# A change to a kernel

A Trainium2 kernel in Tile for eight cores. Each change is traced through the code before it is run; then its result is given, and at the end why.

## The inputs

From the reference program:

~~~python
kernel_name = 'mk_adj_resnorm_d2_adj_r2_654072'
~~~

The reference program's inputs, by name, type and shape, before any split over the cores:

~~~text
x: bfloat16 [64, 128, 64]
adj: bfloat16 [64, 128, 128]
L0_gnn_W1: bfloat16 [150, 64]
L0_gnn_b1: bfloat16 [64]
L0_gnn_W2: bfloat16 [64, 64]
L0_gnn_b2: bfloat16 [64]
L1_gnn_weight: bfloat16 [4, 1, 64, 64]
L1_gnn_bias: bfloat16 [1, 1, 64]
~~~

## The kernel

This version passes the check below.

~~~python
import numpy as np
import ml_dtypes
from concourse import bass, mybir
F32 = mybir.dt.float32
BF = mybir.dt.bfloat16
F16 = mybir.dt.float16
ACT = mybir.ActivationFunctionType
ALU = mybir.AluOpType
AX = mybir.AxisListType
LN2 = float(np.log(2.0))
G = 8
THR = (-1.0, 8.0, 12.0, 16.0, 24.0, 32.0, 1.0e9)
def input_shard_spec():
    c = ("core_a", "core_b", "hbm")
    return {"x": (c, None, None), "adj": (c, None, None)}
def _bf(a):
    return np.asarray(a, np.float32).astype(ml_dtypes.bfloat16)
def _consts():
    ident = np.eye(128, dtype=np.float32)
    i64 = np.zeros((128, 64), np.float32)
    i64[np.arange(128), np.arange(128) % 64] = 1
    tri = (np.arange(128)[:, None] < np.arange(128)[None, :]).astype(np.float32)
    ones = np.ones((128, 128), np.float32)
    row0 = np.zeros((128, 128), np.float32)
    row0[0] = 1
    carg = np.zeros((64, 20, 128), np.float32)
    k = np.arange(150, dtype=np.float64)
    quad = np.zeros((3, 150), np.float32)
    v = np.float32(-0.1 * k * k)
    for r in range(3):
        quad[r] = _bf(v)
        v = np.float32(v - quad[r])
    for q in range(4):
        for i in range(4):
            for blk, col, ks in ((4 * q + i, slice(0, 128), slice(0, 128)), (16 + i, slice(32 * q, 32 * q + 22), slice(128, 150))):
                row = 4 * q + i
                carg[row, blk, col] = -10.0
                carg[16 + row, blk, col] = -10.0
                carg[32 + row, blk, col] = 2.0 * k[ks]
                carg[48:51, blk, col] = quad[:, ks]
    carg = carg.reshape(64, 2560)
    cb = _bf(np.concatenate([ident, i64, tri, ones, row0], 1))
    selg = np.zeros((128, 1024), np.float16)
    for g in range(8):
        selg[g, g * 128:(g + 1) * 128] = 1
    iota = np.tile(np.arange(512, dtype=np.float16), (128, 1))
    ch = np.concatenate([np.eye(128, dtype=np.float16), iota, selg], 1)
    cf = np.zeros((128, 184), np.float32)
    k = np.arange(150, dtype=np.float64)
    e0 = np.exp(-0.1 * k * k)
    cf[:, 0] = e0[:128]
    cf[:22, 1] = e0[128:]
    cf[:, 2] = -LN2
    cf[:, 5:9] = np.arange(128)[:, None] + 128 * np.arange(4)[None]
    cf[:, 9:19] = -0.5
    for t in range(7):
        cf[:, 32 + t * 8:40 + t * 8] = THR[t]
    for t, w in enumerate((4, 4, 8, 8, 32)):
        cf[:, 104 + t * 8:112 + t * 8] = w
        cf[:, 144 + t * 8:152 + t * 8] = 512 >> t
    return cb, _bf(carg), ch, cf
class _Own:
    def __init__(self, pool, suffix):
        self.pool, self.suffix = pool, suffix
    def tile(self, shape, dtype, name):
        return self.pool.tile(shape, dtype, name=name + self.suffix)
def kernel(tc, ins, outs):
    nc = tc.nc
    V, S, P, T, D = nc.vector, nc.scalar, nc.gpsimd, nc.tensor, nc.sync
    cbn, can, chn, cfn = _consts()
    cb_d = nc.inline_tensor(cbn, name="cb_tab")
    ca_d = nc.inline_tensor(can, name="ca_tab")
    ch_d = nc.inline_tensor(chn, name="ch_tab")
    cf_d = nc.inline_tensor(cfn, name="cf_tab")
    with (
        tc.sbuf_pool(name="cst", bufs=1) as cst,
        tc.sbuf_pool(name="wk", bufs=1) as wk,
        tc.sbuf_pool(name="rot", bufs=3) as rot,
        tc.psum_pool(name="big", bufs=2) as pbig,
        tc.psum_pool(name="b0", bufs=1) as bk0,
        tc.psum_pool(name="b1", bufs=1) as bk1,
        tc.psum_pool(name="b2", bufs=1) as bk2,
        tc.psum_pool(name="b3", bufs=1) as bk3,
    ):
        bank = (bk0, bk1, bk2, bk3)
        fl = lambda t: t.rearrange("p a f -> p (a f)")
        mm = lambda o, l, r, st: T.matmul(o, lhsT=l, rhs=r, start=st, stop=False, skip_group_check=True)
        A = wk.tile([128, G, 128], BF, name="A")
        ld = lambda e, a, b: e.dma_start(out=A[:, a:b, :], in_=ins["adj"][a:b].rearrange("g n m -> n g m"))
        CB = cst.tile([128, cbn.shape[1]], BF, name="CB")
        CA = cst.tile([128, 20, 128], BF, name="CA")
        CF = cst.tile([128, cfn.shape[1]], F32, name="CF")
        CH = cst.tile([128, chn.shape[1]], F16, name="CH")
        lca = lambda e, a, b: e.dma_start(out=CA[0:64, a:b, :], in_=ca_d[:, 128 * a:128 * b].rearrange("k (b c) -> k b c", c=128))
        ld(D, 0, 2)
        ld(S, 2, 4)
        D.dma_start(out=CB[:, 0:128], in_=cb_d[:, 0:128])
        lca(D, 0, 8)
        ld(S, 4, 8)
        lca(D, 8, 16)
        D.dma_start(out=CF[:, 32:88], in_=cf_d[:, 32:88])
        D.dma_start(out=CB[:, 192:448], in_=cb_d[:, 192:448])
        D.dma_start(out=CH[:, 128:640], in_=ch_d[:, 128:640])
        lca(D, 16, 20)
        D.dma_start(out=CF[:, 0:32], in_=cf_d[:, 0:32])
        D.dma_start(out=CF[:, 88:184], in_=cf_d[:, 88:184])
        DS = wk.tile([128, 7, 128], BF, name="DS")
        V.memset(DS[:], 0.0)
        V.memset(DS[:, :, 48:51], 1.0)
        P.memset(CA[64:128], 0.0)
        warm = pbig.tile([128, 2, 512], F32, name="warm", tag="big")
        for i in range(11):
            T.matmul(warm[:, i % 2, 0:384], lhsT=DS[:, 6, :], rhs=fl(DS[:, 4:7, :]), start=True, stop=True)
        FI = wk.tile([128, 7, 8], BF, name="FI")
        c8 = wk.tile([128, 8], BF, name="c8")
        V.memset(c8[:], 8.0)
        W1b = cst.tile([128, 2, 128], BF, name="W1b")
        P.memset(W1b[:], 0.0)
        P.dma_start(out=CH[:, 0:128], in_=ch_d[:, 0:128])
        P.dma_start(out=CH[0:8, 640:1664], in_=ch_d[0:8, 640:1664])
        P.dma_start(out=CB[:, 128:192], in_=cb_d[:, 128:192])
        P.dma_start(out=CB[:, 448:], in_=cb_d[:, 448:])
        ident = CB[:, 0:128]
        I64 = CB[:, 128:192]
        tri = CB[:, 192:320]
        ones = CB[:, 320:448]
        row0 = CB[:, 448:576]
        ident16 = CH[:, 0:128]
        iota16 = CH[:, 128:640]
        selg = lambda g: CH[0:8, 640 + 128 * g:768 + 128 * g]
        sq = [wk.tile([128, 16], F32, name=f"sq{c}") for c in range(7)]
        TS = [wk.tile([128, 128], BF, name=f"TS{c}") for c in range(7)]
        pTs = [None] * 7
        def clamp(out, src, E=V):
            E.tensor_scalar(out=out, in0=src, scalar1=-4.0, scalar2=19.0, op0=ALU.max, op1=ALU.min)
        def square(c, E=V):
            d = DS[:, c, 32:48]
            E.tensor_tensor(out=sq[c][:], in0=d, in1=d, op=ALU.mult)
            E.tensor_tensor(out=DS[:, c, 0:16], in0=d, in1=d, op=ALU.mult)
        def low(c, E=V):
            E.tensor_tensor(out=DS[:, c, 16:32], in0=sq[c][:], in1=DS[:, c, 0:16], op=ALU.subtract)
        def turn(c):
            pTs[c] = bank[(0, 1, 2, 3, 1, 2, 3)[c]].tile([128, 128], BF, name=f"pT{c}", tag="b")
            T.transpose(out=pTs[c][:], in_=DS[:, c, :], identity=ident)
        def store(c):
            V.tensor_copy(out=TS[c][:], in_=pTs[c][:])
        top8 = wk.tile([128, G, 8], BF, name="top8")
        A8 = wk.tile([128, G, 128], BF, name="A8")
        mx = lambda g: V.max(out=top8[:, g, :], in_=A[:, g, :])
        mr = lambda g: V.match_replace(out=A8[:, g, :], in_to_replace=top8[:, g, :], in_values=A[:, g, :], imm_value=0.0)
        ctop = lambda c, E=V: clamp(DS[:, c, 32:48].rearrange("p (j g k) -> p g j k", j=2, g=2),
                                    top8[:, 2 * c:2 * c + 2, :].rearrange("p g (j k) -> p g j k", j=2), E)
        NB = 7
        width = [512] * 6 + [384]
        EA = wk.tile([128, NB, 4, 512], BF, name="EA")
        EB = wk.tile([128, NB, 512], BF, name="EB")
        held = {}
        def arg(c, j):
            pa = held[c, j] = pbig.tile([128, 2, 512], F32, name="pa", tag="big")
            for i in range(width[c] // 128):
                for h in range(2):
                    T.matmul(pa[:, h, 128 * i:128 * i + 128], lhsT=CA[:, 4 * (2 * j + h) + i, :], rhs=TS[c][:],
                             start=True, stop=True, skip_group_check=True)
        def ex(c, j):
            n = width[c]
            S.activation(out=EA[:, c, 2 * j:2 * j + 2, 0:n], in_=held[c, j][:, :, 0:n], func=ACT.Exp)
        def arg_tail(cs):
            pb = held[cs] = pbig.tile([128, 2, 512], F32, name="pb", tag="big")
            for u, c in enumerate(cs):
                for i in range(width[c] // 128):
                    T.matmul(pb[:, u, 128 * i:128 * i + 128], lhsT=CA[:, 16 + i, :], rhs=TS[c][:],
                             start=True, stop=True, skip_group_check=True)
        def ex_tail(cs):
            n = max(width[c] for c in cs)
            S.activation(out=EB[:, cs[0]:cs[-1] + 1, 0:n], in_=held[cs][:, 0:len(cs), 0:n], func=ACT.Exp)
        W1a = cst.tile([128, 64], BF, name="W1a")
        D.dma_start(out=W1a[:], in_=ins["L0_gnn_W1"][0:128, :])
        W1c = cst.tile([22, 64], BF, name="W1c")
        D.dma_start(out=W1c[:], in_=ins["L0_gnn_W1"][128:150, :])
        for q in range(4):
            D.dma_start(out=W1b[32 * q:32 * q + 22, q // 2, 64 * (q % 2):64 * (q % 2) + 64], in_=ins["L0_gnn_W1"][128:150, :])
        b1 = cst.tile([128, 1], BF, name="b1")
        b2 = cst.tile([128, 1], BF, name="b2")
        W2 = cst.tile([128, 64], BF, name="W2")
        WL = cst.tile([128, 4, 64], BF, name="WL")
        for h in (0, 64):
            D.dma_start(out=W2[h:h + 64, :], in_=ins["L0_gnn_W2"][:, :])
            D.dma_start(out=b1[h:h + 64, :], in_=ins["L0_gnn_b1"][:].rearrange("(p o) -> p o", o=1))
            D.dma_start(out=b2[h:h + 64, :], in_=ins["L0_gnn_b2"][:].rearrange("(p o) -> p o", o=1))
        b2r = cst.tile([1, 64], BF, name="b2r")
        D.dma_start(out=b2r[:], in_=ins["L0_gnn_b2"][:].rearrange("(o f) -> o f", o=1))
        X = wk.tile([128, G, 64], BF, name="X")
        D.dma_start(out=X[:], in_=ins["x"][:, :, :].rearrange("g n c -> n g c"))
        for h in (0, 64):
            D.dma_start(out=WL[h:h + 64, :, :], in_=ins["L1_gnn_weight"][:, 0, :, :].rearrange("k c o -> c k o"))
        bL = cst.tile([1, 64], BF, name="bL")
        D.dma_start(out=bL[:], in_=ins["L1_gnn_bias"][0, :, :])
        def hidden(c):
            n = width[c]
            pH = held["h", c] = pbig.tile([128, 2, 512], F32, name="pH", tag="big")
            for j in range(2):
                for h in range(2):
                    T.matmul(pH[64 * h:64 * h + 64, j, 0:n], lhsT=W1a[:], rhs=EA[:, c, 2 * j + h, 0:n], start=True, stop=False)
            for j in range(2):
                T.matmul(pH[:, j, 0:n], lhsT=W1b[64 * j:64 * j + 64, j, :], rhs=EB[64 * j:64 * j + 64, c, 0:n], start=False, stop=True)
        def hidden_act(c):
            n = width[c]
            h1 = held["h1", c] = wk.tile([128, 2, 512], BF, name=f"h1_{c}")
            S.activation(out=h1[:, :, 0:n], in_=held["h", c][:, :, 0:n], func=ACT.Softplus, bias=b1f[:])
        def feat(c):
            n = width[c]
            pG = held["g", c] = pbig.tile([128, 2, 512], F32, name="pG", tag="big")
            for j in range(2):
                for h in range(2):
                    T.matmul(pG[64 * j:64 * j + 64, h, 0:n], lhsT=W2[64 * h:64 * h + 64, :], rhs=held["h1", c][64 * h:64 * h + 64, j, 0:n],
                             start=True, stop=True)
        def feat_act(c):
            n = width[c]
            w2 = held["w", c] = wk.tile([128, 2, 512], BF, name=f"w2_{c}")
            S.activation(out=w2[:, :, 0:n], in_=held["g", c][:, :, 0:n], func=ACT.Softplus, bias=b2f[:])
        with tc.manual_schedule(engines={mybir.EngineType.Activation, mybir.EngineType.PE, mybir.EngineType.DVE, mybir.EngineType.Pool}):
            junk = rot.tile([128, 128], BF, name="junk")
            deg = wk.tile([128, G], F32, name="deg")
            for g in range(G):
                S.activation(out=junk[:], in_=A[:, g, :], func=ACT.Sign, accum_out=deg[:, g:g + 1])
            mx(0), mx(1), ctop(0), square(0), mx(2), low(0)
            turn(0)
            mx(3), ctop(1), store(0)
            arg(0, 0)
            ex(0, 0)
            square(1), mx(4), low(1)
            turn(1)
            mx(5), store(1)
            arg(0, 1)
            ex(0, 1)
            ctop(2, P), square(2, P), low(2, P)
            V.tensor_tensor(
                out=FI[:], in0=deg[:].unsqueeze(1).to_broadcast([128, 7, 8]),
                in1=CF[:, 32:88].rearrange("p (t g) -> p t g", t=7), op=ALU.is_gt)
            mx(6)
            dF = wk.tile([128, 6, 8], BF, name="dF")
            V.tensor_tensor(out=dF[:], in0=FI[:, 0:6, :], in1=FI[:, 1:7, :], op=ALU.subtract)
            mx(7)
            ctop(3, P), square(3, P), low(3, P)
            under = wk.tile([128, G, 128], BF, name="under")
            P.tensor_scalar(out=under[:], in0=A[:], scalar1=0.0, scalar2=None, op0=ALU.is_lt)
            pP = bk0.tile([128, 6, 8], F32, name="pP", tag="b")
            mm(pP[:, 1:6, :], tri, dF[:, 1:6, :], True)
            mm(pP[:, 0, :], ones, c8[:], False)
            for g in range(8):
                if g < 7:
                    mm(pP[:, 1:6, g + 1:8], ones, dF[:, 1:6, g:g + 1].to_broadcast([128, 5, 7 - g]), False)
                mm(pP[:, 1:6, :], ones, FI[:, 2:7, g:g + 1].to_broadcast([128, 5, 8]), False)
            mr(0)
            dP = wk.tile([128, 6, 8], F32, name="dP")
            V.tensor_tensor(out=dP[:], in0=pP[:], in1=dF[:], op=ALU.mult)
            arg(1, 0)
            ex(1, 0)
            mr(1)
            pos = wk.tile([128, 8], F32, name="pos")
            V.tensor_reduce(out=pos[:], in_=dP[:].rearrange("p t g -> p g t"), axis=AX.X, op=ALU.add)
            turn(2)
            mr(2)
            sdeg = wk.tile([128, G], F32, name="sdeg")
            arg(1, 1)
            ex(1, 1)
            PG = wk.tile([128, G, 512], BF, name="PG")
            pA = bk0.tile([128, 4, 128], F32, name="pA", tag="b")
            def onehot(g):
                V.tensor_scalar(out=PG[:, g, :], in0=iota16, scalar1=pos[:, g:g + 1], scalar2=None, op0=ALU.is_equal)
            def gather(g):
                for b in range(4):
                    mm(pA[:, b, :], PG[:, g, 128 * b:128 * b + 128], A8[:, g, :], g == 0 and b == 0)
            over = wk.tile([128, 6, 8], BF, name="over")
            P.tensor_scalar(out=over[:, 5, :], in0=deg[:], scalar1=64.0, scalar2=None, op0=ALU.is_gt)
            cw = wk.tile([128, 5, 8], F32, name="cw")
            V.tensor_tensor(out=cw[:], in0=pos[:].unsqueeze(1).to_broadcast([128, 5, 8]),
                            in1=CF[:, 144:184].rearrange("p (t g) -> p t g", t=5), op=ALU.is_lt)
            V.tensor_tensor(out=over[:, 0:5, :], in0=dF[:, 1:6, :], in1=cw[:], op=ALU.is_gt)
            onehot(0), onehot(1), store(2)
            turn(3)
            gather(0)
            onehot(2), mr(3), onehot(3), store(3)
            arg_tail((0, 1))
            ex_tail((0, 1))
            gather(1), gather(2)
            mr(4), onehot(4), mr(5), onehot(5)
            arg(2, 0)
            ex(2, 0)
            gather(3), gather(4)
            mr(6), onehot(6), mr(7), onehot(7)
            pos16 = wk.tile([128, 8], F16, name="pos16")
            V.tensor_copy(out=pos16[:], in_=pos[:])
            arg(2, 1)
            ex(2, 1)
            gather(5), gather(6), gather(7)
            pp = bk2.tile([8, 128], F16, name="pp", tag="b")
            T.transpose(out=pp[:], in_=pos16[:], identity=ident16)
            posT = wk.tile([8, 128], F16, name="posT")
            V.tensor_copy(out=posT[:], in_=pp[:])
            tot = lambda g: V.tensor_reduce(out=sdeg[:, g:g + 1], in_=A[:, g, :], axis=AX.X, op=ALU.add)
            tot(0), tot(1), tot(2)
            arg(3, 0)
            ex(3, 0)
            arg(3, 1)
            ex(3, 1)
            arg_tail((2, 3))
            ex_tail((2, 3))
            W1af = cst.tile([128, 64], F32, name="W1af")
            P.tensor_copy(out=W1af[:], in_=W1a[:])
            W1cf = cst.tile([22, 64], F32, name="W1cf")
            P.tensor_copy(out=W1cf[:], in_=W1c[:])
            W2f = cst.tile([64, 2, 64], F32, name="W2f")
            P.tensor_copy(out=W2f[:], in_=W2[0:64, :].unsqueeze(1).to_broadcast([64, 2, 64]))
            b1f = cst.tile([128, 1], F32, name="b1f")
            P.tensor_copy(out=b1f[:], in_=b1[:])
            onesf = cst.tile([64, 128], F32, name="onesf")
            P.memset(onesf[:], 1.0)
            b2p = cst.tile([1, 64], F32, name="b2p")
            P.tensor_copy(out=b2p[:], in_=b2r[:])
            WD = cst.tile([128, 4, 128], BF, name="WD")
            P.memset(WD[:], 0.0)
            bLr = cst.tile([128, 2, 64], BF, name="bLr")
            P.memset(bLr[:], 0.0)
            rk = wk.tile([128, 4, 8], BF, name="rk")
            for b in range(4):
                V.max(out=rk[:, b, :], in_=pA[:, b, :])
            deep = wk.tile([128, 6, 8], BF, name="deep")
            Aw = wk.tile([128, 128], BF, name="Aw")
            nxt = lambda j: V.max(out=deep[:, j, :], in_=Aw[:])
            drop = lambda j: V.match_replace(out=Aw[:], in_to_replace=deep[:, j, :], in_values=Aw[:], imm_value=0.0)
            V.match_replace(out=Aw[:], in_to_replace=rk[:, 0, :], in_values=pA[:, 0, :], imm_value=0.0)
            clamp(DS[:, 4, 32:48].rearrange("p (b i) -> p b i", b=4), rk[:, :, 0:4])
            clamp(DS[:, 5, 32:48].rearrange("p (q i) -> p q i", q=4)[:, 0:4:3, :], rk[:, 0:2, 4:8])
            nxt(0)
            square(4)
            tot(3)
            drop(0)
            low(4)
            turn(4)
            clamp(DS[:, 5, 36:44], deep[:, 0, :])
            nxt(1)
            square(5)
            tot(4)
            store(4)
            arg(4, 0)
            ex(4, 0)
            drop(1)
            low(5)
            turn(5)
            arg(4, 1)
            ex(4, 1)
            nxt(2)
            tot(5)
            store(5)
            tot(6), tot(7)
            pw = bk2.tile([128, 1], F32, name="pw", tag="b")
            T.matmul(pw[:], lhsT=fl(W2f[:]), rhs=CF[0:64, 2:3], start=True, stop=True)
            pf = bk2.tile([128, 176], F32, name="pf", tag="b")
            for g in range(G):
                mm(pf[:, 48:176], ones, under[:, g, :], g == 0)
            mm(pf[:, 0:48], ones, fl(over[:]), False)
            arg(5, 0)
            ex(5, 0)
            arg(5, 1)
            ex(5, 1)
            arg_tail((4, 5))
            ex_tail((4, 5))
            dv = DS[:, 6, 32:48].rearrange("p (q i) -> p q i", i=4)
            deal = lambda a: clamp(dv[32 * a:32 * a + 32, :, 1:3], deep[0:32, 2 + a, :].rearrange("p (q i) -> p q i", i=2))
            sd1 = wk.tile([128, G], F32, name="sd1")
            P.tensor_scalar(out=sd1[:], in0=sdeg[:], scalar1=1e-37, scalar2=None, op0=ALU.max)
            dinv = wk.tile([128, G], F32, name="dinv")
            P.tensor_tensor(out=dinv[:], in0=sd1[:], in1=CF[:, 9:17], op=ALU.pow)
            gt0 = wk.tile([128, G], F32, name="gt0")
            P.tensor_scalar(out=gt0[:], in0=sdeg[:], scalar1=0.0, scalar2=None, op0=ALU.is_gt)
            P.tensor_tensor(out=dinv[:], in0=dinv[:], in1=gt0[:], op=ALU.mult)
            ndinv = wk.tile([128, G], F32, name="ndinv")
            P.tensor_scalar(out=ndinv[:], in0=dinv[:], scalar1=-1.0, scalar2=None, op0=ALU.mult)
            ez = wk.tile([128, G], F32, name="ez")
            P.tensor_scalar(out=ez[:], in0=sdeg[:], scalar1=0.0, scalar2=None, op0=ALU.is_equal)
            P.tensor_scalar(out=ez[:], in0=ez[:], scalar1=-1.0, scalar2=1.0, op0=ALU.mult, op1=ALU.add)
            dg = wk.tile([128, G, 128], BF, name="dg")
            P.tensor_tensor(out=dg[:], in0=ident.unsqueeze(1).to_broadcast([128, 8, 128]),
                            in1=ez[:].unsqueeze(2).to_broadcast([128, 8, 128]), op=ALU.mult)
            z0 = wk.tile([64, 1], F32, name="z0")
            b2f = cst.tile([128, 1], F32, name="b2f")
            Bn = wk.tile([128, G, 128], BF, name="Bn")
            LT = wk.tile([128, G, 128], BF, name="LT")
            Ln = wk.tile([128, G, 128], BF, name="Ln")
            L2 = wk.tile([128, G, 128], BF, name="L2")
            L3 = wk.tile([128, G, 128], BF, name="L3")
            half = lambda h: range(4 * h, 4 * h + 4)
            def scale(g):
                V.tensor_scalar(out=Bn[:, g, :], in0=A[:, g, :], scalar1=ndinv[:, g:g + 1], scalar2=None, op0=ALU.mult)
            def flip(h, src, name):
                pB = held[name, h] = bank[h].tile([128, 4, 128], BF, name=f"{name}{h}", tag="b")
                for j, g in enumerate(half(h)):
                    T.transpose(out=pB[:, j, :], in_=src[:, g, :], identity=ident)
            def lap(h):
                for j, g in enumerate(half(h)):
                    V.scalar_tensor_tensor(out=LT[:, g, :], in0=held["pB", h][:, j, :], scalar=dinv[:, g:g + 1],
                                           in1=dg[:, g, :], op0=ALU.mult, op1=ALU.add)
            def power(h, src):
                p2 = held["p2", h] = bank[h].tile([128, 4, 128], F32, name=f"p2{h}", tag="b")
                for j, g in enumerate(half(h)):
                    T.matmul(p2[:, j, :], lhsT=Ln[:, g, :], rhs=src[:, g, :], start=True, stop=True, skip_group_check=True)
            def keep(h, dst, name):
                V.tensor_copy(out=dst[:, 4 * h:4 * h + 4, :], in_=held[name, h][:])
            drop(2)
            for a in range(2):
                clamp(dv[64 * a:64 * a + 64, :, 0], deep[0:64, 1, 4 * a:4 * a + 4])
            V.tensor_tensor(out=b2f[:], in0=pw[:], in1=b2[:], op=ALU.add)
            pfs = wk.tile([128, 1], F32, name="pfs")
            V.tensor_reduce(out=pfs[:], in_=pf[:], axis=AX.X, op=ALU.add)
            flag = wk.tile([128, 1], mybir.dt.int32, name="flag")
            V.tensor_scalar(out=flag[:], in0=pfs[:], scalar1=0.5, scalar2=None, op0=ALU.is_gt)
            nf = wk.tile([128, 1], F32, name="nf")
            V.tensor_scalar(out=nf[:], in0=pfs[:], scalar1=0.5, scalar2=None, op0=ALU.is_lt)
            I64n = wk.tile([128, 64], BF, name="I64n")
            V.tensor_scalar(out=I64n[:], in0=I64, scalar1=nf[:], scalar2=None, op0=ALU.mult)
            nxt(3), deal(0)
            drop(3), deal(1)
            nxt(4)
            drop(4), deal(2)
            nxt(5), deal(3)
            posb = wk.tile([128, 1024], F16, name="posb")
            def spread(h):
                pq = bk3.tile([128, 512], F32, name="pq", tag="b")
                for g in range(4):
                    T.matmul(pq[:, 128 * g:128 * g + 128], lhsT=selg(4 * h + g), rhs=posT[:], start=True, stop=True)
                V.tensor_copy(out=posb[:, 512 * h:512 * h + 512], in_=pq[:])
            Sd = wk.tile([128, G, 64], F32, name="Sd")
            P.memset(Sd[:], 1.0 - 128.0 * LN2)
            def dense(i0):
                one = lambda name: bk2.tile([128, 512], F32, name=name, tag="b")
                for c in range(4):
                    clamp(DS[:, c, 32:48].rearrange("p (j g k) -> p g j k", j=2, g=2),
                          A[:, 2 * c:2 * c + 2, bass.ds(i0, 8)].rearrange("p g (j k) -> p g j k", j=2))
                    square(c), low(c)
                    pt = bk2.tile([128, 128], BF, name="ptd", tag="b")
                    T.transpose(out=pt[:], in_=DS[:, c, :], identity=ident)
                    V.tensor_copy(out=TS[c][:], in_=pt[:])
                    for q in range(5):
                        pa = one("pad")
                        for i in range(4):
                            T.matmul(pa[:, 128 * i:128 * i + 128], lhsT=CA[:, 4 * q + i, :], rhs=TS[c][:], start=True, stop=True, skip_group_check=True)
                        S.activation(out=EA[:, c, q, :] if q < 4 else EB[:, c, :], in_=pa[:], func=ACT.Exp)
                    hd = rot.tile([128, 2, 512], BF, name="hd")
                    for j in range(2):
                        ph = one("phd")
                        for h in range(2):
                            T.matmul(ph[64 * h:64 * h + 64, :], lhsT=W1a[:], rhs=EA[:, c, 2 * j + h, :], start=True, stop=False)
                        T.matmul(ph[:], lhsT=W1b[64 * j:64 * j + 64, j, :], rhs=EB[64 * j:64 * j + 64, c, :], start=False, stop=True)
                        S.activation(out=hd[:, j, :], in_=ph[:], func=ACT.Softplus, bias=b1f[:])
                    wd = rot.tile([128, 2, 512], BF, name="wd")
                    for h in range(2):
                        pg = one("pgd")
                        for j in range(2):
                            T.matmul(pg[64 * j:64 * j + 64, :], lhsT=W2[64 * h:64 * h + 64, :], rhs=hd[64 * h:64 * h + 64, j, :], start=True, stop=True)
                        S.activation(out=wd[:, h, :], in_=pg[:], func=ACT.Softplus, bias=b2f[:])
                    ac = bk2.tile([128, 2, 64], F32, name="acd", tag="b")
                    for k in range(4):
                        for h in range(2):
                            mm(ac[:, h, :], wd[:, h, 128 * k:128 * k + 128], I64, k == 0 and h == 0)
                    V.tensor_tensor(out=Sd[:, 2 * c:2 * c + 2, :], in0=Sd[:, 2 * c:2 * c + 2, :], in1=ac[:], op=ALU.add)
            square(6), low(6)
            turn(6)
            store(6)
            arg(6, 0)
            ex(6, 0)
            arg(6, 1)
            ex(6, 1)
            spread(0)
            arg_tail((6,))
            ex_tail((6,))
            spread(1)
            scale(0), scale(1), scale(2), scale(3)
            p0 = bk3.tile([64, 1], F32, name="p0", tag="b")
            T.matmul(p0[:], lhsT=W1af[:], rhs=CF[:, 0:1], start=True, stop=False)
            T.matmul(p0[:], lhsT=W1cf[:], rhs=CF[0:22, 1:2], start=False, stop=True)
            flip(0, Bn, "pB")
            for g in range(4, 8):
                scale(g)
            PT = wk.tile([128, 4, 1024], BF, name="PT")
            for b in (0, 1, 2):
                V.tensor_scalar(out=PT[:, b, :], in0=posb[:], scalar1=CF[:, 5 + b:6 + b], scalar2=None, op0=ALU.is_equal)
            flip(1, Bn, "pB")
            lap(0)
            ET = mybir.EngineType
            run = nc.values_load(flag[0:1, 0:1], engines=[ET.Activation, ET.PE, ET.DVE, ET.Pool, ET.SP], min_val=0, max_val=1)
            with tc.If(run > 0):
                with tc.For_i(0, 128, 8) as i0:
                    dense(i0)
            S.activation(out=z0[:], in_=p0[:], func=ACT.Softplus, bias=b1f[0:64, :])
            lap(1)
            flip(0, LT, "pN")
            keep(0, Ln, "pN")
            hidden(4)
            hidden_act(4)
            flip(1, LT, "pN")
            keep(1, Ln, "pN")
            power(0, LT)
            hidden(5)
            hidden_act(5)
            power(1, LT)
            keep(0, L2, "p2")
            z0b = wk.tile([64, 128], F32, name="z0b")
            V.tensor_scalar(out=z0b[:], in0=onesf[:], scalar1=z0[:], scalar2=-LN2, op0=ALU.mult, op1=ALU.add)
            keep(1, L2, "p2")
            feat(4)
            feat_act(4)
            p1 = bk3.tile([128, 64], F32, name="p1", tag="b")
            T.matmul(p1[:], lhsT=z0b[:], rhs=W2f[:, 0, :], start=True, stop=False)
            T.matmul(p1[:], lhsT=onesf[0:1, :], rhs=b2p[:], start=False, stop=True)
            f0 = wk.tile([128, 64], F32, name="f0")
            S.activation(out=f0[:], in_=p1[:], func=ACT.Softplus)
            hidden(6)
            hidden_act(6)
            power(0, L2)
            keep(0, L3, "p2")
            P.tensor_scalar(out=PT[:, 3, :], in0=posb[:], scalar1=CF[:, 8:9], scalar2=None, op0=ALU.is_equal)
            feat(5)
            feat_act(5)
            power(1, L2)
            keep(1, L3, "p2")
            WC = cst.tile([128, 4, 64], BF, name="WC")
            P.tensor_tensor(out=WC[:, 0, :], in0=WL[:, 0, :], in1=WL[:, 2, :], op=ALU.subtract)
            w3t = cst.tile([128, 64], F32, name="w3t")
            P.tensor_scalar(out=w3t[:], in0=WL[:, 3, :], scalar1=-3.0, scalar2=None, op0=ALU.mult)
            P.tensor_tensor(out=WC[:, 1, :], in0=w3t[:], in1=WL[:, 1, :], op=ALU.add)
            P.tensor_scalar(out=WC[:, 2, :], in0=WL[:, 2, :], scalar1=2.0, scalar2=None, op0=ALU.mult)
            P.tensor_scalar(out=WC[:, 3, :], in0=WL[:, 3, :], scalar1=4.0, scalar2=None, op0=ALU.mult)
            for h in (0, 64):
                P.tensor_copy(out=WD[h:h + 64, :, h:h + 64], in_=WC[h:h + 64, :, :])
            P.tensor_copy(out=bLr[0:1], in_=bL[:].unsqueeze(1).to_broadcast([1, 2, 64]))
            ce = wk.tile([128, 8], F32, name="ce")
            V.tensor_tensor(out=cw[:], in0=cw[:], in1=CF[:, 104:144].rearrange("p (t g) -> p t g", t=5), op=ALU.mult)
            V.tensor_reduce(out=ce[:], in_=cw[:].rearrange("p t g -> p g t"), axis=AX.X, op=ALU.add)
            V.tensor_scalar(out=ce[:], in0=ce[:], scalar1=-1.0, scalar2=120.0, op0=ALU.mult, op1=ALU.add)
            V.tensor_scalar(out=ce[:], in0=ce[:], scalar1=nf[:], scalar2=None, op0=ALU.mult)
            EE = wk.tile([128, G, 64], F32, name="EE")
            V.tensor_tensor(out=EE[:], in0=ce[:].unsqueeze(2).to_broadcast([128, 8, 64]),
                            in1=f0[:].unsqueeze(1).to_broadcast([128, 8, 64]), op=ALU.mult)
            Eh = wk.tile([128, G, 64], BF, name="Eh")
            V.tensor_tensor(out=EE[:], in0=EE[:], in1=Sd[:], op=ALU.add)
            V.tensor_copy(out=Eh[:], in_=EE[:])
            El = wk.tile([128, G, 64], BF, name="El")
            V.tensor_tensor(out=El[:], in0=EE[:], in1=Eh[:], op=ALU.subtract)
            accC = bk3.tile([128, 4, 64], F32, name="accC", tag="b")
            w4 = held["w", 4]
            for k in range(4):
                for j in range(2):
                    mm(accC[:, j:4:2, :], w4[:, j, 128 * k:128 * k + 128], ident, k == 0 and j == 0)
            hidden(0)
            hidden_act(0)
            feat(6)
            feat_act(6)
            w5 = held["w", 5]
            for k in range(4):
                mm(accC[:, 0, :], w5[:, 0, 128 * k:128 * k + 128], I64, False)
            for k in range(4):
                mm(fl(accC[:, 0:2, :]), w5[:, 1, 128 * k:128 * k + 128], ident, False)
            hidden(1)
            hidden_act(1)
            feat(0)
            feat_act(0)
            w6 = held["w", 6]
            for j in range(2):
                for a in range(2):
                    mm(accC[0:64, 0, :], w6[:, j, 64 * a:64 * a + 64], I64, False)
                for a in range(8):
                    mm(accC[0:32, 0, :], w6[:, j, 128 + 32 * a:160 + 32 * a], I64, False)
            sC = wk.tile([128, 4, 64], BF, name="sC")
            V.tensor_scalar(out=sC[:], in0=accC[:], scalar1=nf[:], scalar2=None, op0=ALU.mult)
            mine = wk.tile([128, G, 64], BF, name="mine")
            class Pair:
                def __init__(self, c):
                    self.c = c
                    self.gs = slice(2 * c, 2 * c + 2)
                    self.own = _Own(wk, f"_{c}")
                def first(self):
                    c = self.c
                    self.acc = bank[c].tile([128, 2, 64], F32, name="acc", tag="b")
                    for j in range(2):
                        for b in range(4):
                            g = 2 * c + j
                            mm(self.acc[:, j, :], PT[:, b, 128 * g:128 * g + 128], sC[:, b, :], j == 0 and b == 0)
                    for e in (Eh, El):
                        mm(fl(self.acc[:]), ident, fl(e[:, self.gs, :]), False)
                def red(self):
                    for k in range(4):
                        for j in range(2):
                            mm(self.acc[:, j, :], held["w", self.c][:, j, 128 * k:128 * k + 128], I64n[:], False)
                def stats(self, src, which):
                    st = self.own.tile([128, 2, 6], F32, name=f"st{which}")
                    mv = self.own.tile([128, 2, 2], F32, name=f"mv{which}")
                    ve = self.own.tile([128, 2], F32, name=f"ve{which}")
                    rs = self.own.tile([128, 2], F32, name=f"rs{which}")
                    for j in range(2):
                        V.bn_stats(out=st[:, j, :], in_=src[:, j, :])
                    for j in range(2):
                        V.bn_aggr(out=mv[:, j, :], in_=st[:, j, :])
                    V.tensor_scalar(out=ve[:], in0=mv[:, :, 1], scalar1=1e-5, scalar2=None, op0=ALU.add)
                    P.tensor_tensor(out=rs[:], in0=ve[:], in1=CF[:, 17:19], op=ALU.pow)
                    self.mv, self.rs = mv, rs
                def prod(self):
                    self.xp = self.own.tile([128, 2, 64], F32, name="xp")
                    V.tensor_tensor(out=self.xp[:], in0=self.acc[:], in1=X[:, self.gs, :], op=ALU.mult)
                def norm1(self):
                    self.x1b = self.own.tile([128, 2, 64], BF, name="x1b")
                    for j in range(2):
                        V.tensor_scalar(out=self.x1b[:, j, :], in0=self.xp[:, j, :], scalar1=self.mv[:, j, 0:1],
                                        scalar2=self.rs[:, j:j + 1], op0=ALU.subtract, op1=ALU.mult)
                    self.pX = bank[self.c].tile([128, 128], BF, name="pX", tag="b")
                    T.transpose(out=self.pX[:], in_=fl(self.x1b[:]), identity=ident)
                def xT_(self):
                    self.xT = self.own.tile([128, 128], BF, name="xT")
                    V.tensor_copy(out=self.xT[:], in_=self.pX[:])
                    if self.c >= 2:
                        pZ = pbig.tile([128, 2, 512], F32, name="pZ", tag="big")
                        self.pU, self.po = pZ[:, 0, 0:384], pZ[:, 1, 0:128]
                    else:
                        self.pU = bank[self.c].tile([128, 384], F32, name="pU", tag="b")[:]
                    T.matmul(self.pU, lhsT=self.xT[:], rhs=fl(WD[:, 1:4, :]), start=True, stop=True, skip_group_check=True)
                def ucopy(self):
                    self.U = self.own.tile([128, 3, 2, 64], BF, name="U")
                    Uf = self.U[:].rearrange("p k j f -> p (k j f)")
                    if self.c >= 2:
                        S.activation(out=Uf, in_=self.pU, func=ACT.Identity)
                    else:
                        V.tensor_copy(out=Uf, in_=self.pU)
                def cheb(self):
                    if self.c < 2:
                        self.po = bank[self.c].tile([128, 128], F32, name="po", tag="b")[:]
                    mm(self.po, self.xT[:], WD[:, 0, :], True)
                    mm(self.po, row0, fl(bLr[:]), False)
                    mm(self.po, ident, fl(self.x1b[:]), False)
                    for kk, Lk in enumerate((LT, L2, L3)):
                        for j in range(2):
                            mm(self.po[:, 64 * j:64 * j + 64], Lk[:, 2 * self.c + j, :], self.U[:, kk, j, :], False)
                    self.pv = self.po.rearrange("p (j f) -> p j f", j=2)
                def out_stats(self):
                    self.stats(self.pv, 1)
                def norm2(self, js=(0, 1), eng="a"):
                    if eng == "a":
                        nm = self.own.tile([128, 2], F32, name="nm")
                        V.scalar_tensor_tensor(out=nm[:], in0=self.mv[:, :, 0], scalar=-1.0, in1=self.rs[:], op0=ALU.mult, op1=ALU.mult)
                    for j in js:
                        o = mine[:, 2 * self.c + j, :]
                        if eng == "a":
                            S.activation(out=o, in_=self.pv[:, j, :], func=ACT.Identity, scale=self.rs[:, j:j + 1], bias=nm[:, j:j + 1])
                        else:
                            V.tensor_scalar(out=o, in0=self.pv[:, j, :], scalar1=self.mv[:, j, 0:1], scalar2=self.rs[:, j:j + 1],
                                            op0=ALU.subtract, op1=ALU.mult)
            p = [Pair(c) for c in range(4)]
            s1 = lambda q: (q.prod(), q.stats(q.xp, 0))
            hidden(2)
            hidden_act(2)
            p[0].first()
            feat(1)
            feat_act(1)
            p[0].red()
            s1(p[0])
            p[1].first(), p[2].first(), p[3].first()
            hidden(3)
            hidden_act(3)
            p[0].norm1()
            p[1].red()
            feat(2)
            feat_act(2)
            p[0].xT_()
            s1(p[1])
            feat(3)
            feat_act(3)
            p[0].ucopy()
            p[0].cheb()
            p[1].norm1()
            p[0].out_stats()
            p[1].xT_()
            p[2].red()
            p[1].ucopy()
            s1(p[2])
            p[0].norm2()
            p[1].cheb()
            p[3].red()
            p[1].out_stats()
            s1(p[3])
            p[2].norm1()
            p[1].norm2()
            p[2].xT_()
            p[2].ucopy()
            p[3].norm1()
            p[2].cheb()
            p[3].xT_()
            p[3].ucopy()
            p[2].out_stats()
            p[3].cheb()
            p[2].norm2()
            p[3].out_stats()
            p[3].norm2(eng="v")
        parts = ((0, 2), (2, 4), (4, 6), (6, 8))
        recv = [wk.tile([128, 8, 64 * (b - a)], BF, name=f"every{a}") for a, b in parts]
        with tc.collective(replica_groups=[list(range(8))], shared_outs=[h[:] for h in recv], sems=len(parts)) as cc:
            for i, (a, b) in enumerate(parts):
                cc.remote_dma_broadcast_einops(recv[i][:], fl(mine[:, a:b, :]), remote_sem=cc.sems[i],
                                               repeat="R p f -> S p R f")
            for i in range(len(parts)):
                cc.wait_inc(cc.sems[i], 16, acquire=[recv[i][:]])
        for i, (a, b) in enumerate(parts):
            for g in range(a, b):
                (D, S)[g % 2].dma_start(out=outs[0].rearrange("(r g) n f -> g n r f", g=8)[g],
                                        in_=recv[i][:, :, 64 * (g - a):64 * (g - a) + 64])
~~~

## The check

Each version is built for the chip and then run in the instruction-level simulator with its race detector on. The run must end, and the outputs must be finite and agree with the reference within bounds. A version can fail by a data race, a semaphore race, a deadlock, NaN or inf, wrong values, a read of memory that it has not written, or a refusal by the build. The simulator fills memory that was never written with NaN and refuses most reads of bytes that still belong to an earlier tile. Tile gives a tile its slot at its first write; tiles of one tag take their slots in the order in which the code first writes them, while other ready work may be reordered; a deadlock over slots is found when the kernel is built.

## Change 1, to the kernel above

~~~diff
--- before.py
+++ after.py
@@ -242,8 +242,6 @@
             V.tensor_tensor(out=dF[:], in0=FI[:, 0:6, :], in1=FI[:, 1:7, :], op=ALU.subtract)
             mx(7)
             ctop(3, P), square(3, P), low(3, P)
-            under = wk.tile([128, G, 128], BF, name="under")
-            P.tensor_scalar(out=under[:], in0=A[:], scalar1=0.0, scalar2=None, op0=ALU.is_lt)
             pP = bk0.tile([128, 6, 8], F32, name="pP", tag="b")
             mm(pP[:, 1:6, :], tri, dF[:, 1:6, :], True)
             mm(pP[:, 0, :], ones, c8[:], False)
@@ -267,16 +265,11 @@
             PG = wk.tile([128, G, 512], BF, name="PG")
             pA = bk0.tile([128, 4, 128], F32, name="pA", tag="b")
             def onehot(g):
-                V.tensor_scalar(out=PG[:, g, :], in0=iota16, scalar1=pos[:, g:g + 1], scalar2=None, op0=ALU.is_equal)
+                (P if g in (6, 7) else V).tensor_scalar(out=PG[:, g, :], in0=iota16, scalar1=pos[:, g:g + 1], scalar2=None, op0=ALU.is_equal)
             def gather(g):
                 for b in range(4):
                     mm(pA[:, b, :], PG[:, g, 128 * b:128 * b + 128], A8[:, g, :], g == 0 and b == 0)
-            over = wk.tile([128, 6, 8], BF, name="over")
-            P.tensor_scalar(out=over[:, 5, :], in0=deg[:], scalar1=64.0, scalar2=None, op0=ALU.is_gt)
-            cw = wk.tile([128, 5, 8], F32, name="cw")
-            V.tensor_tensor(out=cw[:], in0=pos[:].unsqueeze(1).to_broadcast([128, 5, 8]),
-                            in1=CF[:, 144:184].rearrange("p (t g) -> p t g", t=5), op=ALU.is_lt)
-            V.tensor_tensor(out=over[:, 0:5, :], in0=dF[:, 1:6, :], in1=cw[:], op=ALU.is_gt)
+            onehot(6), onehot(7)
             onehot(0), onehot(1), store(2)
             turn(3)
             gather(0)
@@ -288,7 +281,7 @@
             arg(2, 0)
             ex(2, 0)
             gather(3), gather(4)
-            mr(6), onehot(6), mr(7), onehot(7)
+            mr(6), mr(7)
             pos16 = wk.tile([128, 8], F16, name="pos16")
             V.tensor_copy(out=pos16[:], in_=pos[:])
             arg(2, 1)
@@ -296,10 +289,8 @@
             gather(5), gather(6), gather(7)
             pp = bk2.tile([8, 128], F16, name="pp", tag="b")
             T.transpose(out=pp[:], in_=pos16[:], identity=ident16)
-            posT = wk.tile([8, 128], F16, name="posT")
-            V.tensor_copy(out=posT[:], in_=pp[:])
             tot = lambda g: V.tensor_reduce(out=sdeg[:, g:g + 1], in_=A[:, g, :], axis=AX.X, op=ALU.add)
-            tot(0), tot(1), tot(2)
+            tot(0)
             arg(3, 0)
             ex(3, 0)
             arg(3, 1)
@@ -329,43 +320,54 @@
             Aw = wk.tile([128, 128], BF, name="Aw")
             nxt = lambda j: V.max(out=deep[:, j, :], in_=Aw[:])
             drop = lambda j: V.match_replace(out=Aw[:], in_to_replace=deep[:, j, :], in_values=Aw[:], imm_value=0.0)
+            under = wk.tile([128, G, 128], BF, name="under")
+            P.tensor_scalar(out=under[:], in0=A[:], scalar1=0.0, scalar2=None, op0=ALU.is_lt)
+            clamp(DS[:, 4, 32:48].rearrange("p (b i) -> p b i", b=4), rk[:, :, 0:4])
+            square(4)
             V.match_replace(out=Aw[:], in_to_replace=rk[:, 0, :], in_values=pA[:, 0, :], imm_value=0.0)
-            clamp(DS[:, 4, 32:48].rearrange("p (b i) -> p b i", b=4), rk[:, :, 0:4])
-            clamp(DS[:, 5, 32:48].rearrange("p (q i) -> p q i", q=4)[:, 0:4:3, :], rk[:, 0:2, 4:8])
-            nxt(0)
-            square(4)
-            tot(3)
-            drop(0)
             low(4)
             turn(4)
+            nxt(0)
+            clamp(DS[:, 5, 32:48].rearrange("p (q i) -> p q i", q=4)[:, 0:4:3, :], rk[:, 0:2, 4:8])
             clamp(DS[:, 5, 36:44], deep[:, 0, :])
-            nxt(1)
-            square(5)
-            tot(4)
             store(4)
             arg(4, 0)
             ex(4, 0)
-            drop(1)
+            square(5)
+            drop(0)
             low(5)
+            posT = wk.tile([8, 128], F16, name="posT")
+            V.tensor_copy(out=posT[:], in_=pp[:])
             turn(5)
             arg(4, 1)
             ex(4, 1)
+            nxt(1)
+            tot(1)
+            store(5)
+            arg(5, 0)
+            ex(5, 0)
+            drop(1)
+            tot(2), tot(3)
             nxt(2)
-            tot(5)
-            store(5)
+            tot(4), tot(5)
+            drop(2)
             tot(6), tot(7)
+            arg(5, 1)
+            ex(5, 1)
+            arg_tail((4, 5))
+            ex_tail((4, 5))
+            over = wk.tile([128, 6, 8], BF, name="over")
+            V.tensor_scalar(out=over[:, 5, :], in0=deg[:], scalar1=64.0, scalar2=None, op0=ALU.is_gt)
+            cw = wk.tile([128, 5, 8], F32, name="cw")
+            V.tensor_tensor(out=cw[:], in0=pos[:].unsqueeze(1).to_broadcast([128, 5, 8]),
+                            in1=CF[:, 144:184].rearrange("p (t g) -> p t g", t=5), op=ALU.is_lt)
+            V.tensor_tensor(out=over[:, 0:5, :], in0=dF[:, 1:6, :], in1=cw[:], op=ALU.is_gt)
             pw = bk2.tile([128, 1], F32, name="pw", tag="b")
             T.matmul(pw[:], lhsT=fl(W2f[:]), rhs=CF[0:64, 2:3], start=True, stop=True)
             pf = bk2.tile([128, 176], F32, name="pf", tag="b")
             for g in range(G):
                 mm(pf[:, 48:176], ones, under[:, g, :], g == 0)
             mm(pf[:, 0:48], ones, fl(over[:]), False)
-            arg(5, 0)
-            ex(5, 0)
-            arg(5, 1)
-            ex(5, 1)
-            arg_tail((4, 5))
-            ex_tail((4, 5))
             dv = DS[:, 6, 32:48].rearrange("p (q i) -> p q i", i=4)
             deal = lambda a: clamp(dv[32 * a:32 * a + 32, :, 1:3], deep[0:32, 2 + a, :].rearrange("p (q i) -> p q i", i=2))
             sd1 = wk.tile([128, G], F32, name="sd1")
@@ -407,18 +409,8 @@
                     T.matmul(p2[:, j, :], lhsT=Ln[:, g, :], rhs=src[:, g, :], start=True, stop=True, skip_group_check=True)
             def keep(h, dst, name):
                 V.tensor_copy(out=dst[:, 4 * h:4 * h + 4, :], in_=held[name, h][:])
-            drop(2)
             for a in range(2):
                 clamp(dv[64 * a:64 * a + 64, :, 0], deep[0:64, 1, 4 * a:4 * a + 4])
-            V.tensor_tensor(out=b2f[:], in0=pw[:], in1=b2[:], op=ALU.add)
-            pfs = wk.tile([128, 1], F32, name="pfs")
-            V.tensor_reduce(out=pfs[:], in_=pf[:], axis=AX.X, op=ALU.add)
-            flag = wk.tile([128, 1], mybir.dt.int32, name="flag")
-            V.tensor_scalar(out=flag[:], in0=pfs[:], scalar1=0.5, scalar2=None, op0=ALU.is_gt)
-            nf = wk.tile([128, 1], F32, name="nf")
-            V.tensor_scalar(out=nf[:], in0=pfs[:], scalar1=0.5, scalar2=None, op0=ALU.is_lt)
-            I64n = wk.tile([128, 64], BF, name="I64n")
-            V.tensor_scalar(out=I64n[:], in0=I64, scalar1=nf[:], scalar2=None, op0=ALU.mult)
             nxt(3), deal(0)
             drop(3), deal(1)
             nxt(4)
@@ -467,63 +459,66 @@
             square(6), low(6)
             turn(6)
             store(6)
+            V.tensor_tensor(out=b2f[:], in0=pw[:], in1=b2[:], op=ALU.add)
+            pfs = wk.tile([128, 1], F32, name="pfs")
+            V.tensor_reduce(out=pfs[:], in_=pf[:], axis=AX.X, op=ALU.add)
+            flag = wk.tile([128, 1], mybir.dt.int32, name="flag")
+            V.tensor_scalar(out=flag[:], in0=pfs[:], scalar1=0.5, scalar2=None, op0=ALU.is_gt)
+            nf = wk.tile([128, 1], F32, name="nf")
+            V.tensor_scalar(out=nf[:], in0=pfs[:], scalar1=0.5, scalar2=None, op0=ALU.is_lt)
+            I64n = wk.tile([128, 64], BF, name="I64n")
+            V.tensor_scalar(out=I64n[:], in0=I64, scalar1=nf[:], scalar2=None, op0=ALU.mult)
             arg(6, 0)
             ex(6, 0)
+            spread(0)
             arg(6, 1)
             ex(6, 1)
-            spread(0)
+            spread(1)
+            PT = wk.tile([128, 4, 1024], BF, name="PT")
+            for b in (0, 1):
+                V.tensor_scalar(out=PT[:, b, :], in0=posb[:], scalar1=CF[:, 5 + b:6 + b], scalar2=None, op0=ALU.is_equal)
+            for g in range(4):
+                scale(g)
             arg_tail((6,))
             ex_tail((6,))
-            spread(1)
-            scale(0), scale(1), scale(2), scale(3)
-            p0 = bk3.tile([64, 1], F32, name="p0", tag="b")
-            T.matmul(p0[:], lhsT=W1af[:], rhs=CF[:, 0:1], start=True, stop=False)
-            T.matmul(p0[:], lhsT=W1cf[:], rhs=CF[0:22, 1:2], start=False, stop=True)
-            flip(0, Bn, "pB")
-            for g in range(4, 8):
-                scale(g)
-            PT = wk.tile([128, 4, 1024], BF, name="PT")
-            for b in (0, 1, 2):
-                V.tensor_scalar(out=PT[:, b, :], in0=posb[:], scalar1=CF[:, 5 + b:6 + b], scalar2=None, op0=ALU.is_equal)
-            flip(1, Bn, "pB")
-            lap(0)
             ET = mybir.EngineType
             run = nc.values_load(flag[0:1, 0:1], engines=[ET.Activation, ET.PE, ET.DVE, ET.Pool, ET.SP], min_val=0, max_val=1)
             with tc.If(run > 0):
                 with tc.For_i(0, 128, 8) as i0:
                     dense(i0)
+            hidden(4)
+            hidden_act(4)
+            p0 = bk3.tile([64, 1], F32, name="p0", tag="b")
+            T.matmul(p0[:], lhsT=W1af[:], rhs=CF[:, 0:1], start=True, stop=False)
+            T.matmul(p0[:], lhsT=W1cf[:], rhs=CF[0:22, 1:2], start=False, stop=True)
+            flip(0, Bn, "pB")
+            hidden(5)
+            hidden_act(5)
             S.activation(out=z0[:], in_=p0[:], func=ACT.Softplus, bias=b1f[0:64, :])
+            for g in range(4, 8):
+                scale(g)
+            lap(0)
+            feat(4)
+            feat_act(4)
+            flip(1, Bn, "pB")
+            P.tensor_scalar(out=PT[:, 3, :], in0=posb[:], scalar1=CF[:, 8:9], scalar2=None, op0=ALU.is_equal)
             lap(1)
             flip(0, LT, "pN")
-            keep(0, Ln, "pN")
-            hidden(4)
-            hidden_act(4)
-            flip(1, LT, "pN")
-            keep(1, Ln, "pN")
-            power(0, LT)
-            hidden(5)
-            hidden_act(5)
-            power(1, LT)
-            keep(0, L2, "p2")
+            hidden(6)
+            hidden_act(6)
             z0b = wk.tile([64, 128], F32, name="z0b")
             V.tensor_scalar(out=z0b[:], in0=onesf[:], scalar1=z0[:], scalar2=-LN2, op0=ALU.mult, op1=ALU.add)
-            keep(1, L2, "p2")
-            feat(4)
-            feat_act(4)
+            keep(0, Ln, "pN")
+            feat(5)
+            feat_act(5)
             p1 = bk3.tile([128, 64], F32, name="p1", tag="b")
             T.matmul(p1[:], lhsT=z0b[:], rhs=W2f[:, 0, :], start=True, stop=False)
             T.matmul(p1[:], lhsT=onesf[0:1, :], rhs=b2p[:], start=False, stop=True)
+            flip(1, LT, "pN")
             f0 = wk.tile([128, 64], F32, name="f0")
             S.activation(out=f0[:], in_=p1[:], func=ACT.Softplus)
-            hidden(6)
-            hidden_act(6)
-            power(0, L2)
-            keep(0, L3, "p2")
-            P.tensor_scalar(out=PT[:, 3, :], in0=posb[:], scalar1=CF[:, 8:9], scalar2=None, op0=ALU.is_equal)
-            feat(5)
-            feat_act(5)
-            power(1, L2)
-            keep(1, L3, "p2")
+            keep(1, Ln, "pN")
+            V.tensor_scalar(out=PT[:, 2, :], in0=posb[:], scalar1=CF[:, 7:8], scalar2=None, op0=ALU.is_equal)
             WC = cst.tile([128, 4, 64], BF, name="WC")
             P.tensor_tensor(out=WC[:, 0, :], in0=WL[:, 0, :], in1=WL[:, 2, :], op=ALU.subtract)
             w3t = cst.tile([128, 64], F32, name="w3t")
@@ -548,23 +543,31 @@
             El = wk.tile([128, G, 64], BF, name="El")
             V.tensor_tensor(out=El[:], in0=EE[:], in1=Eh[:], op=ALU.subtract)
             accC = bk3.tile([128, 4, 64], F32, name="accC", tag="b")
+            hidden(0)
+            hidden_act(0)
             w4 = held["w", 4]
             for k in range(4):
                 for j in range(2):
                     mm(accC[:, j:4:2, :], w4[:, j, 128 * k:128 * k + 128], ident, k == 0 and j == 0)
-            hidden(0)
-            hidden_act(0)
+            power(0, LT)
             feat(6)
             feat_act(6)
+            keep(0, L2, "p2")
             w5 = held["w", 5]
             for k in range(4):
                 mm(accC[:, 0, :], w5[:, 0, 128 * k:128 * k + 128], I64, False)
             for k in range(4):
                 mm(fl(accC[:, 0:2, :]), w5[:, 1, 128 * k:128 * k + 128], ident, False)
+            power(1, LT)
+            keep(1, L2, "p2")
             hidden(1)
             hidden_act(1)
+            power(0, L2)
+            keep(0, L3, "p2")
             feat(0)
             feat_act(0)
+            power(1, L2)
+            keep(1, L3, "p2")
             w6 = held["w", 6]
             for j in range(2):
                 for a in range(2):
~~~

### Trace

1. Hunks in order.
- Hunk 1: removes the early Pool write of `under` (SBUF [128,8,128]).
- Hunk 2: `onehot` for g = 6, 7 goes to Pool, writing `PG[:, 6:8, :]`. `over` and `cw` leave this place.
- Hunk 3: Vector loses `onehot(6)` and `onehot(7)`; `mr(6), mr(7)` stay.
- Hunk 4: the `posT` copy out of `pp` (pool b2, tag "b") moves later, and `tot(1), tot(2)` move.
- Hunk 5: `under`, clamps, `square`/`low` 4 and 5, `nxt`/`drop` and `tot` are reordered. `arg(5,*)` and `arg_tail((4,5))` move ahead of `pw` and `pf` (both pool b2, tag "b", bufs=1). `over` and `cw` are written before `pf`, and `drop(2)` comes earlier.
- Hunk 6: removes the reads of `pw` (`b2f`) and `pf` (`pfs`), with `flag`, `nf`, `I64n`.
- Hunk 7: these return after `store(6)`. `spread`, `PT`, `scale`, `p0`, the flips, `lap` and the hidden/feat chain are interleaved differently around the `If`; banks 0, 1, 3 and tag "big".
- Hunk 8: `power`/`keep` move among the `accC` matmuls; banks 0, 1, 3.

2. Pool one-hots. `onehot(6), onehot(7)` read `iota16` (SBUF fp16) and `pos[:, g:g+1]` (SBUF fp32) and write bf16 SBUF. No PSUM operand appears, so the Trainium skill's ban on Pool touching PSUM is not met. `pos` is written by the Vector reduction before `turn(2)`. `gather(6)` and `gather(7)` read PG later on PE, an engine-to-engine dependency that Tile tracks. Each Q7 core reads its own partitions of `pos`, which Vector wrote. Closed.

3. The `pp` slot. Does `turn(5)`, which uses bank index 2, meet a live `pp`? Vector order is now `low(5)`, then `V.tensor_copy(out=posT[:], in_=pp[:])`, with `turn(5)` after it on PE. The copy waits only on the earlier `T.transpose(out=pp[:], ...)`. So `pp` frees before `turn(5)` needs bank 2. `posT` is first read by `spread(0)`, later. Closed.

4. The deep chain. `match_replace` writes Aw, then `nxt(0)`, `drop(0)`, `nxt(1)`, `drop(1)`, `nxt(2)`, `drop(2)`, and later `nxt(3)`. The sequence over Aw and `deep` is unchanged. DS column 5 gets 32:36 and 44:48 from rk and 36:44 from `deep[:, 0, :]`, all before `square(5)`. DS column 4 is clamped, squared and lowered before `turn(4)`. Closed with the right values.

5. Tag "big" around chunks 4 and 5. PE order is arg(4,0), arg(4,1), arg(5,0), arg(5,1), arg_tail(4,5). Activation order is the matching ex list. With two slots, the third tile waits for the first ex, which waits on no later PE work. `store(5)` on Vector comes after `turn(5)`, and PE reaches that before `arg(5,0)`. Closed.

6. `pw` and `pf`. Both come from `bk2.tile(..., tag="b")` with bufs=1, so they share one slot. The writes on PE are, in order:
`T.matmul(pw[:], lhsT=fl(W2f[:]), ...)`
`mm(pf[:, 48:176], ones, under[:, g, :], g == 0)` for g = 0..7, then `mm(pf[:, 0:48], ones, fl(over[:]), False)`.
The first `pf` write needs pw's slot back, which needs pw's last accessor finished. The only reader of `pw` is `V.tensor_tensor(out=b2f[:], in0=pw[:], in1=b2[:], op=ALU.add)`. Is that reader reachable on Vector without PE passing `pf`?

7. Vector before the change, run by hand: after `tot(6), tot(7)` came `drop(2)`, two clamps from `deep[:, 1]`, then the `b2f` add. None waits on PE work after `pw`. The slot came back, `pf` was written, and `pfs` read it. So the old order had no cycle even though `pf` precedes the `b2f` line in the text.

8. Vector after the change: the `over` and `cw` operations, two clamps, `nxt(3), deal(0)`, `drop(3), deal(1)`, `nxt(4)`, `drop(4), deal(2)`, `nxt(5), deal(3)`, `square(6), low(6)`, `store(6)`, and only then the `b2f` add. `store(6)` is `V.tensor_copy(out=TS[c][:], in_=pTs[c][:])` with c = 6. Its source is written by `turn(6)`, `T.transpose(out=pTs[c][:], in_=DS[:, c, :], identity=ident)`, on PE.

9. PE after the change: arg_tail(4,5), `pw`, eight `pf` matmuls plus the `over` one, then `turn(6)`. No PE work that Vector needs lies between `pf` and `turn(6)`. The loop is therefore:
- `pf` (g = 0) waits for pw's slot, held until `b2f`.
- `b2f` stands behind `store(6)` on Vector.
- `store(6)` waits for `turn(6)`.
- `turn(6)` stands behind `pf` on PE.

10. Can one edge be dropped? The first edge holds because one slot serves the tag and `pw` is still unread. The third is a true data dependency through `pTs[6]`. The second and fourth are engine order. The block is under `tc.manual_schedule(engines={Activation, PE, DVE, Pool})`, which names PE and DVE, so their order is read as the written order. Its implementation is not printed; were free reordering allowed, `turn(6)` could go ahead of `pf`, since it uses bank 3, and the cycle would vanish. At the hardware level the Trainium skill's TensorE page says MATMULs start and complete in program order, and a transpose is a MATMUL. Its PSUM page calls Vector a strict FIFO. So a written order that closes the loop cannot be undone on the chip.

11. Remaining places, briefly. `spread(0)` in bank 3 follows `store(6)`, and `spread(1)` follows the first pq copy. `flag` is written before `values_load`. `p0` is read by z0 after hidden_act(5), and `z0b` precedes p1. Bank 0 runs pB, pN, p2 (LT), p2 (L2), each with its Vector reader ahead of the next PE writer. Bank 1 does likewise with `lap(1)`, `keep(1, Ln)` and `keep(1, L2)`. In the hidden/feat chain, Activation order matches PE order: 4, 5, feat 4, 6, feat 5, 0, feat 6. `PT[:, 2]` and `PT[:, 3]` are written before `first()`. No second fault found.

12. Weighing. The one fault is the slot cycle of steps 6 to 9, present on every run since nothing in it depends on data or timing. It needs only written order on PE and DVE, which the manual schedule states. A cycle over slots is found when the kernel is built, ahead of any value check. The forecast is a deadlock in bank pool b2 between `pw` and `pf`; the remaining doubt is the unprinted scheduling rule.

Verdict before the run: it deadlocks (chance of passing: 5 in 100).

### Result

The version deadlocked.

~~~text
concourse.bass_interp.DeadlockException: Deadlock detected!
Tile pf_546 (needed by I-547, InstMatmult from kernel.py::87) is waiting for a slot of tag 'b' of pool 'b2' (bufs=1); all of that tag's slots are held by pw_544.
If the tiles on a line above must be live at the same time, raise bufs= for their tag or give some of them another tag.
Core 0, ins I-548, InstMatmult from kernel.py::87 deadlocked waiting for instruction I-547, InstMatmult from kernel.py::87 to start in instruction I-548
Core 0, ins I-549, InstMatmult from kernel.py::87 deadlocked waiting for instruction I-548, InstMatmult from kernel.py::87 to start in instruction I-549
Core 0, ins I-595, InstMatmult from kernel.py::144 deadlocked waiting for instruction I-555, InstMatmult from kernel.py::87 to start in instruction I-595
Core 0, ins I-596, InstTensorCopy from kernel.py::146 deadlocked waiting for instruction I-595, InstMatmult from kernel.py
~~~

## Trying a fix

Steps 6 to 9 found this: `pf_546`, needed by I-547, waits for the one b2 slot that `pw_544` holds; the copy I-596, whose line is cut, is `store(6)`, behind transpose I-595, which waits for I-555, the ninth `pf` matmul. `b2f` must be added before `store(6)`.

~~~diff
--- before.py
+++ after.py
@@ -412,4 +412,5 @@
             for a in range(2):
                 clamp(dv[64 * a:64 * a + 64, :, 0], deep[0:64, 1, 4 * a:4 * a + 4])
+            V.tensor_tensor(out=b2f[:], in0=pw[:], in1=b2[:], op=ALU.add)
             nxt(3), deal(0)
             drop(3), deal(1)
@@ -460,5 +461,4 @@
             turn(6)
             store(6)
-            V.tensor_tensor(out=b2f[:], in0=pw[:], in1=b2[:], op=ALU.add)
             pfs = wk.tile([128, 1], F32, name="pfs")
             V.tensor_reduce(out=pfs[:], in_=pf[:], axis=AX.X, op=ALU.add)
~~~

The `b2f` add now follows the two `deep[:, 1]` clamps and waits only for `pw`, which PE writes before `pf`, so the slot returns and PE reaches `turn(6)`. The `pf` reader may stay after `store(6)`, since the next b2 tile is inside the `If`, behind it. No tile or count is added. A second cycle in the reordered banks 0, 1 and 3 could have been hidden; their written orders show none, so a pass is likely. Chance of passing: 91 in 100.

The patched version passed the check.

The run confirms that the earlier `b2f` add frees the slot and that the other moves pass; the patched version was not run on a chip. It cures the fault for the check and gives up only that line's later place. "waits only for `pw`" leaves out `b2`, which the add also reads. "must be added before `store(6)`" is too strong: moving the `pw` and `pf` matmuls behind `turn(6)` would also open the ring.

## Why change 1 failed

Tile keeps a slot until its tile's last access, a rule the message does not spell out, and `tc.manual_schedule` keeps the written order of PE and DVE. A reader of the sole slot's tile may therefore not stand behind work that PE does after the next tile. Before the change the pair was safe because no Vector instruction between `tot(7)` and the `b2f` add needed PE work queued after `pw`.

On a chip. The build stops while the instructions are being ordered, so no program exists and nothing reaches a chip.

The trace in hindsight. The forecast was right. Steps 6 to 9 decided it, and step 7 rightly found the old order free of a cycle. Step 10 rested on an unprinted implementation, reading `tc.manual_schedule` as keeping written order; the message supports that for PE, since I-595 waits for I-555 although their banks differ. The edge from the `b2f` add to `store(6)` on Vector is not in the printed part of the message, but moving that add alone was enough to pass. Step 11 names no second fault, and the patched version, which keeps those other moves unchanged, showed none.

To carry over. When a read of a single-buffered tile is moved later under a manual schedule, check whether any instruction now ahead of it on its engine needs, directly or through others, work that is queued behind the first write of the next tile of the same tag.
